# A change to a kernel

A Trainium2 kernel in raw Bass. Each change is traced through the code before it is run; then its result is given, and at the end why.

## The inputs

The reference program's inputs, by name, type and shape:

~~~text
x: float32 [16, 128, 256]
fside_S2_0: float32 [128]
ctx_2048: float32 [16, 128, 256]
L0_xattn_k: float32 [16, 256]
L0_ffn_gate_w: float32 [16, 256]
L0_ffn_w_gate_up: float32 [16, 256, 352]
L0_ffn_w_down: float32 [16, 176, 256]
L0_ffn_shared_gate_up: float32 [256, 704]
L0_ffn_shared_down: float32 [352, 256]
L1_xattn_ssm_kernel: float32 [16, 256]
L1_xattn_D: float32 [16]
L1_ffn_ln_w: float32 [256]
L1_ffn_ff_ln_w: float32 [256]
L1_ffn_wq: float32 [256, 2048]
L1_ffn_wk: float32 [256, 512]
L1_ffn_wv: float32 [256, 512]
L1_ffn_wo: float32 [2048, 256]
L1_ffn_wg: float32 [256, 16]
L1_ffn_w1: float32 [16, 256, 256]
L1_ffn_w3: float32 [16, 256, 256]
L1_ffn_w2: float32 [16, 256, 256]
~~~

## The kernel

This version passes the check below. Parts that the changes do not touch are left out, as marked.

~~~python
from contextlib import ExitStack
import numpy as np
import concourse.bass as bass
from concourse import mybir
F32 = mybir.dt.float32
I32 = mybir.dt.int32
U32 = mybir.dt.uint32
ALU = mybir.AluOpType
ACT = mybir.ActivationFunctionType
AX = mybir.AxisListType
P = 128
NB = 16
D = 256
EPS = 1e-5
MH = 16
MD = 8
# ... lines 17 to 19 left out
KROWS = [88, 128]
SI = 352
SCH = [128, 128, 96]
QH, KH, HD = 32, 8, 64
QCH = 6
EROWS = NB * P + P
DUMMY = E * EROWS
XROWS = DUMMY + P
XCOLS = D + E + 1
NTOK = NB * P
TILES = [NTOK * k // P + E for k in TOPK]
TMAX = max(TILES) + 4
def ds(start, size):
    return bass.ds(start, size)
def program(nc, x, ctx, conv_k, skip, gate_t, gu, dn, sgu, sdn, dvec, lnw, fflnw,
            wq, wk, wv, wo, wg, w1, w3, w2, cos, sin, out):
    es = ExitStack()
    with es:
        def sb(name, shape, dt=F32):
            return es.enter_context(nc.sbuf_tensor(name, shape, dt))
        def sem(name):
            return es.enter_context(nc.semaphore(name))
        PS = es.enter_context(nc.psum_tensor("PS", [P, 8, 512], F32))
        X = sb("X", [P, NB, D])
        WREG = sb("WREG", [P, 24576])
        WOR = sb("WOR", [P, 16 * D])
        SCR = sb("SCR", [P, 17600])
        ident = sb("ident", [P, P])
# ... lines 48 to 53 stand in the diff
        token_id = sb("token_id", [P, NB], I32)
        zrow = sb("zrow", [P, XCOLS])
        skip_s = sb("skip_s", [P, 2])
        wg_s = sb("wg_s", [P, 2, E])
        st6 = sb("st6", [P, NB, 6])
# ... lines 59 to 64 stand in the diff
        mcum = sb("mcum", [P, 5, E])
        tab = sb("tab", [1, 5 * TMAX // 2 + 1 + E], I32)
        cnt_s = sb("cnt_s", [P, 6, E])
        tau = sb("tau", [P, 1])
        n_pair = sb("n_pair", [1, 1], I32)
        cnt_i = sb("cnt_i", [P, 2 * E], I32)
        CONSTS = 15
        ENDS = 2 * TMAX + 1
        PACKED = 2 * TMAX + 1 + E
        def packed(eng, i):
            pk = eng.value_load(tab[0:1, ds(i + PACKED, 1)], min_val=0, max_val=E ** 3 - 1)
            return pk % E, (pk // E) % E, pk // (E * E)
        def carve(region, at, *dims, parts=P):
            n = int(np.prod(dims))
            v = region[0:parts, at:at + n]
            if len(dims) == 2:
                v = v.rearrange("p (a b) -> p a b", a=dims[0])
            elif len(dims) == 3:
                v = v.rearrange("p (a b c) -> p a b c", a=dims[0], b=dims[1])
            elif len(dims) == 4:
                v = v.rearrange("p (a b c d) -> p a b c d", a=dims[0], b=dims[1], c=dims[2])
            return v
        GU = carve(WREG, 0, 2, E, 2 * INTER[0])
        DN = carve(WREG, 11264, 2, E, D, parts=88)
        SGU = carve(WREG, 19456, 2, 2 * SI)
        SDN = carve(WREG, 20864, 3, D)
        GT0 = carve(WREG, 21632, 2, E)
        W13 = carve(WREG, 0, 2, E, 2 * INTER[1])
        W2 = carve(WREG, 16384, 2, E, D)
        WQ = carve(WREG, 16384, 2, QH * HD)
        WK = carve(WREG, 20480, 2, KH * HD)
        WV = carve(WREG, 21504, 2, KH * HD)
        WO = carve(WOR, 0, 16, D)
        cT = carve(SCR, 0, 2, NB, P)
        vT = carve(SCR, 4096, 2, NB, P)
# ... lines 100 to 106 stand in the diff
        gtmp = [carve(WOR, 3072 + 512 * u, 2, D) for u in range(2)]
        hTa = carve(SCR, 4096, 2, NB * P)
        HR0 = [carve(SCR, 8192 + 4 * XCOLS * u, 4, XCOLS) for u in range(2)]
        sgT = carve(WOR, 0, 3, 4 * P)
        aTg = carve(WOR, 12 * P, 3, 4 * P)
        R_AT = [16384, 17240]
        def route_bufs(at, nb, k):
            r = {}
            for name, dims in (("LG", (nb, E)), ("TV", (nb, 8)), ("EX", (nb, E)), ("TIF", (nb, k)),
                               ("OH", (nb, k, E)), ("M", (nb, E)), ("EM", (nb, E)), ("DEN", (nb,)),
                               ("RD", (nb,)), ("RK", (nb, E)), ("RS", (nb, E)), ("PR", (nb, k, E)), ("PF", (nb, k))):
                n = int(np.prod(dims))
                r[name] = carve(SCR, at, *dims)
                at += n
            return r
        RB = [route_bufs(R_AT[0], 4, 2), route_bufs(R_AT[1], 1, 4)]
        TI = [sb("TI0", [P, 4, 8], U32), sb("TI1", [P, 1, 8], U32)]
        POS0 = [sb(f"POS0{u}", [P, 4, 2], I32) for u in range(2)]
        POS1 = sb("POS1", [P, 1, 4], I32)
        o = 11200
        xt = [carve(SCR, o + 280 * u, XCOLS) for u in range(2)]; o += 560
        xTt = [carve(SCR, o + 256 * u, 2, P) for u in range(2)]; o += 512
        sg = [carve(SCR, o + 256 * u, 256) for u in range(2)]; o += 512
        am = [carve(SCR, o + 256 * u, 256) for u in range(2)]; o += 512
        aTt = carve(SCR, o, 2, P); o += 256
        yt = [carve(SCR, o + 256 * u, D) for u in range(2)]; o += 512
        meta = [carve(SCR, o + 20 * u, E + 1) for u in range(2)]; o += 40
        ids = [sb(f"row_tokens{u}", [P, 1], I32) for u in range(2)]
# ... lines 135 to 153 left out
        kTd = carve(SCR, o, KH, P); o += KH * P
        Vs = carve(SCR, o, 2, KH * HD); o += 2 * KH * HD
        SM = [[carve(SCR, o + 1024 * i + 512 * par, 4, P) for par in range(2)] for i in range(2)]
        o += 2048
        PT = [carve(SCR, o + 512 * par, 4, P) for par in range(2)]; o += 1024
        On = carve(SCR, o, 512); o += 512
        OT = carve(SCR, o, 16, P); o += 16 * P
        mx = [carve(SCR, o + 8 * i, 2, 4) for i in range(2)]; o += 16
        nbias = [carve(SCR, o + 8 * i, 2, 4) for i in range(2)]; o += 16
        rs = [carve(SCR, o + 8 * i, 2, 4) for i in range(2)]; o += 16
        rinv = [carve(SCR, o + 8 * i, 2, 4) for i in range(2)]; o += 16
        h2T = carve(SCR, o, 2, P); o += 2 * P
        HR1 = carve(SCR, o, 1, XCOLS); o += XCOLS
        assert o <= R_AT[1]
        toe = [nc.dram_tensor(f"toeplitz{n}", [MH, P, D], F32, kind="Internal") for n in range(2)]
        xs = [nc.dram_tensor(f"rows_by_expert{n}", [XROWS, XCOLS], F32, kind="Internal") for n in range(2)]
        acc = [nc.dram_tensor(f"stream{n}", [NTOK + P, D], F32, kind="Internal") for n in range(2)]
        consts = sem("consts_made")
        x_in, misc_in = [sem(f"x{q}_in") for q in range(4)], sem("misc_in")
        toe_out = [sem(f"toeplitz{n}_out") for n in range(2)]
        ws_in, we_in = sem("shared_weights_in"), sem("expert_weights_in")
        wd_in, wr_in, w2_in = sem("w13_in"), sem("attention_weights_in"), sem("w2_in")
        wo_in = sem("wo_in")
        d_in = sem("attention_tables_in")
        call_in = [sem(f"ctx_rows{n}_in") for n in range(2)]
        t_in = [sem(f"toeplitz{u}_in") for u in range(4)]
        dve_seq = sem("dve_seq")
# ... lines 181 to 186 stand in the diff
        kv_ready, y_full, z_ready, dl_ready = sem("kv_ready"), sem("y_full"), sem("z_ready"), sem("delta_ready")
        dt_full, x_done = sem("dt_full"), sem("x_done")
        h_ready = [sem(f"h_ready{n}") for n in range(2)]
        ht_full = sem("ht_full")
        ht_taken = sem("ht_taken")
        lg_full = sem("logits_full")
        lg_taken = sem("logits_taken")
        m_ready = [sem(f"picks_ready{n}") for n in range(2)]
        rk_full = sem("rank_full")
        rk_taken = [sem(f"rank_taken{n}") for n in range(2)]
        ex_in = [sem(f"gate_shifted{n}") for n in range(2)]
        ex_out = [sem(f"gate_exp{n}") for n in range(2)]
        row_ready = [sem(f"row_ready{n}") for n in range(2)]
        pos_ready = [sem(f"pos_ready{n}") for n in range(2)]
        scattered0 = [sem(f"scattered0_{u}") for u in range(2)]
        scattered1 = sem("scattered1")
        cnt_full = [sem(f"count_full{n}") for n in range(2)]
        tab_ready = [sem(f"tables_ready{n}") for n in range(2)]
        ends_ready = [sem(f"ends_ready{n}") for n in range(2)]
        tile_ready = [sem(f"tile_columns_ready{n}") for n in range(2)]
        tile_full = [sem(f"tile_rows_full{n}") for n in range(2)]
        pad_act = sem("padding_in_by_act")
        pad_in = [sem(f"padding_in{n}") for n in range(2)]
        acc_in = [sem(f"stream_out{n}") for n in range(2)]
        up_full, sg_ready, at_ready, dn_full, dn_taken = (
            sem("shared_up_full"), sem("shared_silu"), sem("shared_act"), sem("shared_down_full"),
            sem("shared_down_taken"))
# ... lines 214 to 229 left out
        def need(eng, s, v):
            if isinstance(v, int) and v <= 0:
                return
            eng.wait_ge(s, v)
        def settle(eng, s):
            eng.sem_inc(s, 1)
# ... lines 236 to 240 left out
            def link(self, ins):
                self.k += 1
                ins.then_inc(self.s, 1)
                self.eng.wait_ge(self.s, self.value())
# ... lines 245 to 263 left out
        def steps(eng, body, chain=None, per=0):
            for b in (-1, 0, 1):
                body(b)
            with eng.Fori(2, NB - 2) as b:
# ... lines 268 to 276 left out
        def _(sp):
            def toeplitz(n, i, u):
                h = i * 4 + u
                if n or not isinstance(i, int):
                    sp.wait_ge(y_full, h * 2 + (32 * n - 2))
# ... lines 282 to 284 left out
            def mix(n):
# ... lines 286 to 308 left out
                with sp.Fori(1, 4) as i:
# ... lines 310 to 320 left out
            def pads(n, last):
                sp.wait_ge(ends_ready[n], 1)
                with sp.Fori(0, last) as e:
                    r = sp.value_load(tab[0:1, ds(e + ENDS, 1)], min_val=0, max_val=DUMMY)
                    sp.dma_start(xs[n][ds(r, P), :], zrow[:]).then_inc(pad_in[n], 16)
            def moe(n, pad_count, between):
                m = ML[n]
                for s in ([scattered1] if n else scattered0):
# ... lines 329 to 340 left out
                with sp.Fori(0, pairs) as i:
# ... lines 342 to 348 left out
            sp.dma_start(skip_s[:, 0:1], skip.rearrange("(p a) -> p a", a=1)).then_inc(misc_in, 16)
            dv = dvec.rearrange("(p a) -> p a", a=1)
            dsrc = bass.AP(tensor=dv.tensor, offset=dv.offset, ap=[[1, MH], [0, MD], [1, 1]])
            sp.dma_start(skip_s[:, 1:2], dsrc).then_inc(misc_in, 16)
# ... lines 353 to 366 left out
            sp.dma_start(CALL, ctx.rearrange("b p l -> p b l")).then_inc(call_in[1], 16)
# ... lines 368 to 374 left out
            with sp.Fori(0, NB - 1) as b:
# ... lines 376 to 386 left out
        def _(pool):
# ... lines 388 to 392 left out
                pool.wait_ge(consts, made[0])
            mk(g.memset(zrow[:], 0.0))
            mk(g.memset(ones[:], 1.0))
            mk(g.memset(ident[:], 0.0))
            mk(g.affine_select(out=ident[:], in_=ident[:], compare_op=ALU.not_equal, fill=1.0, base=0,
                               pattern=[[-1, P]], channel_multiplier=1))
            mk(g.affine_select(out=tri[:], in_=ones[:], compare_op=ALU.is_gt, fill=0.0, base=0,
                               pattern=[[1, P]], channel_multiplier=-1))
            mk(g.affine_select(out=group[:], in_=ones[:], compare_op=ALU.is_ge, fill=0.0, base=0,
                               pattern=[[-MD, MH], [0, MD]], channel_multiplier=1))
            mk(g.affine_select(out=group[:], in_=group[:], compare_op=ALU.is_ge, fill=0.0, base=MD - 1,
                               pattern=[[MD, MH], [0, MD]], channel_multiplier=-1))
            mk(g.iota(iota_e[:], pattern=[[1, E]], base=0, channel_multiplier=0,
                      allow_small_or_imprecise_dtypes=True))
            mk(g.iota(row_e[:], pattern=[[EROWS, E]], base=0, channel_multiplier=0,
                      allow_small_or_imprecise_dtypes=True))
            mk(g.memset(le_e[:], 1.0))
            mk(g.affine_select(out=le_e[:], in_=le_e[:], compare_op=ALU.is_ge, fill=0.0, base=0,
                               pattern=[[1, E], [-1, E]], channel_multiplier=0))
            mk(g.iota(token_id[:], pattern=[[P, NB]], base=0, channel_multiplier=1))
            mk(g.iota(zrow[:, D + E:XCOLS].bitcast(I32), pattern=[[0, 1]], base=NTOK, channel_multiplier=1))
            mk(g.memset(mhalf[:], -0.5))
            mk(g.iota(tau[:], pattern=[[0, 1]], base=0, channel_multiplier=P, allow_small_or_imprecise_dtypes=True))
            assert made[0] == CONSTS
            def root(rnd, dst):
                pool.wait_ge(ve_ready, rnd + 1)
                g.tensor_tensor(dst, VE, mhalf[:], ALU.pow).then_inc(rstd_ready, 1)
# ... lines 420 to 438 stand in the diff
                settle(pool, pool_settled)
                for j in range(j_count):
                    for k in range(TOPK[n]):
                        g.indirect_dma_start(
                            out=xs[n][:, :], out_offset=bass.IndirectOffsetOnAxis(ap=pos[:, j, k:k + 1], axis=0),
                            in_=rows[:, j, :], in_offset=None).then_inc(done, 16)
            def moe(n):
                m = ML[n]
                pool.sem_inc(m["ok"], 2)
                pool.wait_ge(acc_in[n], (16 if n else 4) * 16 + 16)
                pool.wait_ge(tab_ready[n], 1)
                pairs = pool.value_load(tab[0:1, 2 * TMAX:2 * TMAX + 1], min_val=1, max_val=TILES[n] // 2 + 1)
                with pool.Fori(0, pairs) as i:
                    for u in range(2):
                        t = i * 2 + u
                        pool.wait_ge(m["id"], t + 1)
                        pool.wait_ge(m["y"], t + 1)
                        settle(pool, pool_settled)
                        settle(pool, pool_settled)
                        g.indirect_dma_start(
                            out=acc[n][:, :], out_offset=bass.IndirectOffsetOnAxis(
                                ap=ids[u][:], axis=0),
                            in_=yt[u], in_offset=None, compute_op=ALU.add).then_inc(added[n], 16)
                        pool.wait_ge(added[n], t * 16 + 16)
                        pool.sem_inc(m["ok"], 1)
                pool.wait_ge(m["act"], pairs * 2 + 2)
                pool.wait_ge(m["xt_ready"], pairs * 2 + 2)
                pool.wait_ge(m["meta"], pairs * 2 + 2)
                pool.sem_inc(moe_done[n], 1)
            def rope(p, n):
                if n == 0:
                    need(pool, td_full, turned(p, 2, -1))
                pool.wait_ge(rope_taken, p * 5 + (n + 1))
                if n:
                    q = Qr[:, (n - 1) * 512:n * 512]
                    g.tensor_tensor(q, q, Bt[n % 2], ALU.add).then_inc(rp_ready, 1)
                else:
                    def twice(v):
                        return v.rearrange("p (g d) -> p g d", g=KH).unsqueeze(2).to_broadcast([P, KH, 2, HD])
                    g.tensor_tensor(Kd, twice(KA), twice(Bt[0]), ALU.add).then_inc(rp_ready, 1)
# ... lines 479 to 486 left out
            if True:
# ... lines 488 to 494 left out
                def body(b):
# ... lines 496 to 499 left out
                    if there(b - 2):
                        scatter(1, b - 2, 1, POS1, HR1, scattered1)
# ... lines 502 to 510 left out
        def _(act):
            a = nc.scalar
            act.dma_start(CALL, ctx.rearrange("b p l -> p b l")).then_inc(call_in[0], 16)
            for n in range(2):
                k0 = conv_k[n * MH:n * MH + 1, P:P + 1]
                src = bass.AP(tensor=k0.tensor, offset=k0.offset, ap=[[P + D, MH], [-1, P], [1, D]])
                act.dma_start(toe[n][:, :, :], src).then_inc(toe_out[n], 16)
            act.sem_inc(vt_taken, 2)
            def mix(n):
                with act.Fori(0, NB // 2) as i:
                    for u in range(2):
# ... lines 522 to 524 left out
                        if n == 0:
                            a.copy(cT[:, :, ds(b, 1), :].rearrange("p k b s -> p k (b s)"), src[:, 1])
# ... lines 527 to 531 left out
            def ffn0():
                def silu(s, c):
                    act.wait_ge(up_full, 3 * s + c + 1)
                    need(act, at_ready, 3 * s + c - 2)
# ... lines 536 to 551 left out
            def moe(n):
# ... lines 553 to 559 left out
                def silu(t, u):
                    act.wait_ge(m["up_full"], t + 1)
                    need(act, m["act"], t)
# ... lines 563 to 568 left out
                with act.Fori(0, pairs) as i:
# ... lines 570 to 576 left out
            def side_copy(b, k, dst, cols, waits=()):
                act.wait_ge(side_full, side(b, k))
                for s, v in waits:
                    need(act, s, v)
# ... lines 581 to 607 left out
            if True:
# ... lines 609 to 640 left out
                act.wait_ge(ends_ready[1], 1)
                with act.Fori(E // 2, E) as e:
                    r = act.value_load(tab[0:1, ds(e + ENDS, 1)], min_val=0, max_val=DUMMY)
                    act.dma_start(xs[1][ds(r, P), :], zrow[:]).then_inc(pad_act, 16)
                moe(1)
        @block.tensor
        def _(pe):
            mm, tr = nc.tensor.matmul, nc.tensor.transpose
            pe.sem_inc(vt_full, 2)
            pe.sem_inc(y_full, 4)
            pe.wait_ge(consts, CONSTS)
            def mix(n):
                if n == 0:
                    pe.wait_ge(call_in[0], 16)
                def turn(b, u):
                    pe.wait_ge(vt_taken, b + (NB * n + 1))
                    if n == 0:
                        for k in range(2):
                            tr(PS[:, u, D + k * P:D + (k + 1) * P], CALL[:, b, k * P:(k + 1) * P], ident[:])
                    pe.wait_ge(v_ready, b + (NB * n + 1))
                    for k in range(2):
                        ins = tr(PS[:, u, k * P:(k + 1) * P], Vb[u][:, k * P:(k + 1) * P], ident[:])
                    ins.then_inc(vt_full, 1)
                if n == 0:
                    for b in range(NB):
                        turn(b, b % 2)
                else:
# ... lines 668 to 682 stand in the diff
                        pe.wait_ge(t_in[u], i * 16 + (MH // 4 * 16 * n + 16))
                        for blk in range(2):
                            pe.wait_ge(kv_ready, h * 2 + (32 * n + blk + 1))
                            pe.wait_ge(z_ready, h * 2 + (32 * n + blk + 1))
                            for half in range(2):
                                bank = PS[:, 4 * (u % 2) + 2 * blk + half, :]
                                c = slice(512 * half, 512 * half + 512)
                                if blk:
                                    mm(bank, TZ[u][:, P:D], kv[u % 2][0][:, c], start=True, stop=False)
                                ins = mm(bank, TZ[u][:, 0:P], kv[u % 2][blk][:, c], start=(blk == 0), stop=True)
                            ins.then_inc(y_full, 1)
                pe.wait_ge(z_ready, 4 + 32 * (n + 1))
                pe.wait_ge(dl_ready, 2 + 32 * (n + 1))
                for p in range(8):
                    for q in range(4):
                        ins = tr(PS[:, p, q * P:(q + 1) * P], dT[:, q % 2, 2 * p + q // 2, :], ident[:])
                    ins.then_inc(dt_full, 1)
            def rank(n, nb, bank, cols, full):
                mm(bank[:, 0:cols], tri[:], RB[n]["M"].rearrange("p b e -> p (b e)"), start=True, stop=False)
                mm(bank[:, 0:cols], ones[:], mcum[:, 0:nb, :].rearrange("p b e -> p (b e)"),
                   start=False, stop=True).then_inc(full, 1)
            def ffn0():
                pe.wait_ge(ws_in, 64)
                for g in range(6):
                    s = g - 2
                    if g < 4:
                        for j in range(4):
                            pe.wait_ge(h_ready[0], 4 * g + j + 1)
                            if j == 0:
                                need(pe, lg_taken, g)
                            elif j == 1:
                                need(pe, rk_taken[0], g)
# ... lines 715 to 722 left out
                    if g < 4:
                        pe.wait_ge(ht_taken, 4 * g + 4)
                        for j in range(4):
                            b = 4 * g + j
                            for k in range(2):
                                ins = mm(PS[:, 6, j * E:(j + 1) * E], hTa[:, k, b * P:(b + 1) * P], GT0[:, k, :],
# ... lines 729 to 742 left out
                    if s >= 0:
                        pe.wait_ge(at_ready, 3 * s + 3)
                        for j in range(4):
                            if j % 2 == 0:
                                need(pe, dn_taken, 2 * s - 1 + j // 2)
                            for c in range(3):
                                r = SCH[c]
                                ins = mm(PS[:, 4 + j // 2, (j % 2) * D:(j % 2 + 1) * D],
# ... lines 751 to 753 left out
            def up(s, c):
                need(pe, at_ready, 3 * s + c - 1)
                r = SCH[c]
                for half in range(2):
                    for k in range(2):
                        c0 = half * SI + c * P
                        ins = mm(PS[0:r, 2 * ((3 * s + c) % 2) + half, :], SGU[:, k, c0:c0 + r],
                                 hTa[:, k, 4 * P * s:4 * P * (s + 1)], start=(k == 0), stop=(k == 1))
                ins.then_inc(up_full, 1)
            def count(n):
                mm(PS[:, 7, 0:E], ones[:], mcum[:, 0, :], start=True, stop=True).then_inc(cnt_full[n], 1)
# ... lines 765 to 769 left out
            def moe(n):
# ... lines 771 to 781 left out
                def ups(t, u, e):
                    pe.wait_ge(m["xt_ready"], t + 1)
                    need(pe, m["act"], t)
                    for k in range(2):
                        ins = mm(PS[:, 2 + u, 0:2 * inter], xTt[u][:, k, :],
                                 up[:, k, ds(e, 1), :].rearrange("p e j -> p (e j)"), start=(k == 0), stop=(k == 1))
                    ins.then_inc(m["up_full"], 1)
                pe.sem_inc(m["down_full"], 1)
                pe.sem_inc(m["t2_full"], 1)
# ... lines 791 to 798 left out
                with pe.Fori(0, pairs) as i:
                    e = packed(pe, i)
                    for u in range(2):
# ... lines 802 to 811 left out
                        for k in range(2):
                            ins = mm(PS[:, 6 + u, 0:D], aTt[0:kr, k, :],
# ... lines 814 to 816 left out
            def side_turn(b, k, src, s, v, n):
                pe.wait_ge(s, v)
                need(pe, side_taken, side(b, k - 1))
# ... lines 820 to 822 left out
            def proj(p, c):
                if c == 0:
                    need(pe, rope_taken, p * 5)
                elif c == 1:
                    need(pe, v_taken, p)
                elif c == 4:
                    need(pe, wo_taken, p - 1)
# ... lines 830 to 832 left out
                for k in range(2):
                    ins = mm(PS[:, 2 if c in (0, 4) else 3, :], hT[:, k, :], w[:, k, :], start=(k == 0), stop=(k == 1))
                ins.then_inc(proj_full, 1)
            def q_t(b, i, p):
                c = (i - 1) % 4
                pe.wait_ge(rp_ready, p * 5 + (c + 2))
                need(pe, ta_taken, turned(b, 2 * i + 1))
                need(pe, td_taken, turned(b, 2 * i + 1))
# ... lines 841 to 846 left out
            def score(b, i):
# ... lines 848 to 850 left out
                need(pe, sm_taken, b * 8 + 2 * i)
                for r in range(8):
# ... lines 853 to 855 left out
                    ins = mm(PS[:, par, q * P:(q + 1) * P], qT[rows, h // 2, :], kTd[rows, h // 4, :],
# ... lines 857 to 859 left out
            def p_t(b, i):
                pe.wait_ge(ex_ready, b * 4 + i)
                need(pe, ta_taken, turned(b, 2 * i))
                need(pe, td_taken, turned(b, 2 * i))
# ... lines 864 to 867 left out
            def pv(b, i, p):
# ... lines 869 to 872 left out
                need(pe, o_taken, b * 4 + (i - 1))
                for r in range(8):
                    g = (8 * ((i - 1) % 4) + r) // 4
                    ins = mm(PS[:, 6, r * HD:(r + 1) * HD], PT[r % 2][:, r // 2, :],
# ... lines 877 to 879 left out
            def w_o(b, half):
# ... lines 881 to 883 left out
                for t in range(8 * half, 8 * half + 8):
                    ins = mm(PS[:, 2, 0:D], OT[:, t, :], WO[:, t, :], start=(t == 0), stop=(t == 15))
                if half:
                    ins.then_inc(wo_full, 1)
            def logits(b):
                need(pe, side_taken, side(b, 2))
                for k in range(2):
                    ins = mm(PS[:, 7, 0:E], h2T[:, k, :], wg_s[:, k, :], start=(k == 0), stop=(k == 1))
                ins.then_inc(side_full, 1)
            def rank1(b):
                pe.wait_ge(m_ready[1], b - 1)
                need(pe, side_taken, side(b, 4))
# ... lines 896 to 903 left out
            if True:
# ... lines 905 to 907 left out
                def body(b):
                    for i in range(4):
# ... lines 910 to 935 left out
                        if i == 3 and there(b - 1):
                            side_turn(b, 8, HR1[:, 0, 0:D], row_feat, b, 2)
# ... lines 938 to 949 left out
        @block.vector
        def _(dve):
            v = nc.vector
            ch = Chain(dve, dve_seq)
            dve.sem_inc(g_taken, 2)
            dve.sem_inc(g_res, 2)
            dve.sem_inc(z_ready, 4)
            dve.sem_inc(dl_ready, 2)
            dve.wait_ge(consts, CONSTS)
            def ln_stats(rnd, arrived=None):
                for q in range(4):
                    if arrived is not None:
                        dve.wait_ge(arrived[q], 16)
                    with dve.Fori(4 * q, 4 * q + 4) as b:
                        v.bn_stats(st6[:, ds(b, 1), :].rearrange("p b f -> p (b f)"),
                                   X[:, ds(b, 1), :].rearrange("p b l -> p (b l)")).then_inc(st_done, 1)
                dve.wait_ge(st_done, NB * (rnd + 1))
                ch.link(v.tensor_tensor(s12[:], st6[:, :, 1:3], st6[:, :, 4:6], ALU.add))
                ch.link(v.tensor_tensor(dd, st6[:, :, 1], st6[:, :, 4], ALU.subtract))
                ch.link(v.tensor_scalar(MEAN, s12[:, :, 0], 0.5, None, ALU.mult))
                ch.link(v.tensor_tensor(dd, dd, dd, ALU.mult))
                ch.link(v.tensor_scalar(M2, s12[:, :, 1], 1.0 / D, None, ALU.mult))
                ch.link(v.scalar_tensor_tensor(out=VAR, in0=dd, scalar=0.25, in1=M2, op0=ALU.mult, op1=ALU.add))
                v.tensor_scalar(VE, VAR, EPS, None, ALU.add).then_inc(ve_ready, 1)
                dve.wait_ge(rstd_ready, rnd + 1)
            def mix(n):
                post = cT if n == 0 else vT
# ... lines 977 to 995 stand in the diff
                        dve.wait_ge(g_full, p + (8 * n + 1))
                        dve.wait_ge(g_res, p + (8 * n + 1))
                        v.tensor_tensor(gtmp[u], PS[:, 2 + u, :].rearrange("p (b l) -> p b l", b=2),
                                        CALL[:, ds(p * 2, 2), :], ALU.mult).then_inc(g_taken, 1)
                        dve.wait_ge(g_taken, p + (8 * n + 3))
                        xp = X[:, ds(p * 2, 2), :]
                        v.tensor_tensor(xp, xp, gtmp[u], ALU.add).then_inc(g_res, 1)
                dve.wait_ge(vt_taken, 2 + NB * (n + 1))
                dve.wait_ge(g_full, 8 * (n + 1))
                dve.wait_ge(g_res, 8 * (n + 1) + 2)
                with dve.Fori(0, MH // 2) as i:
                    for u in range(2):
                        h = i * 2 + u
                        for blk in range(2):
                            dve.wait_ge(y_full, h * 2 + (32 * n + blk + 5))
                            dve.wait_ge(dl_ready, h * 2 + (32 * n + blk + 1))
                            a = post[:, blk, :, ds(h * MD, MD)].unsqueeze(3).to_broadcast([P, NB, MD, MD])
                            y = PS[:, 4 * u + 2 * blk:4 * u + 2 * blk + 2, :].rearrange(
                                "p k (b i j) -> p (k b) i j", i=MD, j=MD)
                            v.tensor_tensor(zb[blk].rearrange("p (b i j) -> p b i j", i=MD, j=MD), y, a, ALU.mult)\
                                .then_inc(z_ready, 1)
                        for blk in range(2):
                            dve.wait_ge(z_ready, h * 2 + (32 * n + blk + 5))
                            v.tensor_reduce(dT[:, blk, :, ds(h * MD, MD)],
                                            zb[blk].rearrange("p (b i j) -> p b j i", i=MD, j=MD),
                                            AX.X, ALU.add).then_inc(dl_ready, 1)
                for p in range(8):
                    dve.wait_ge(dt_full, 8 * n + p + 1)
                    xp = X[:, 2 * p:2 * p + 2, :].rearrange("p b l -> p (b l)")
                    v.tensor_tensor(xp, xp, PS[:, p, :], ALU.add).then_inc(x_done, 1)
            def picks(n, nb, r):
                R, k = RB[n], TOPK[n]
                for j in range(nb):
# ... lines 1029 to 1032 left out
                v.tensor_tensor(R["EX"], R["LG"], R["TV"][:, :, 0:1].to_broadcast([P, nb, E]),
                                ALU.subtract).then_inc(ex_in[n], 1)
                ch.link(v.tensor_copy(R["TIF"], TI[n][:, :, 0:k]))
                ch.link(v.tensor_tensor(
                    R["OH"], iota_e[:].unsqueeze(1).unsqueeze(1).to_broadcast([P, nb, k, E]),
                    R["TIF"].unsqueeze(3).to_broadcast([P, nb, k, E]), ALU.is_equal))
                ch.link(v.tensor_reduce(R["M"], R["OH"].rearrange("p b k e -> p b e k"), AX.X, ALU.add))
                for j in range(nb):
                    ins = v.tensor_tensor(mcum[:, j + 1, :], mcum[:, j, :], R["M"][:, j, :], ALU.add)
# ... lines 1042 to 1044 left out
            def places(n, nb, bank, r, rows, pos):
                R, k = RB[n], TOPK[n]
                dve.wait_ge(ex_out[n], r + 1)
                ch.link(v.tensor_tensor(R["EM"], R["EX"], R["M"], ALU.mult))
                ch.link(v.tensor_reduce(R["DEN"], R["EX"] if n == 0 else R["EM"], AX.X, ALU.add))
                ch.link(v.reciprocal(R["RD"], R["DEN"]))
                v.tensor_tensor(rows[:, :, D:D + E], R["EM"], R["RD"].unsqueeze(2).to_broadcast([P, nb, E]),
                                ALU.mult).then_inc(row_ready[n], 1)
                if n == 0:
                    dve.wait_ge(rk_full, r + 1)
                ch.link(v.tensor_tensor(R["RK"], bank.rearrange("p (b e) -> p b e", e=E),
                                        row_e[:].unsqueeze(1).to_broadcast([P, nb, E]), ALU.add))
                v.tensor_copy(mcum[:, 0, :], mcum[:, nb, :]).then_inc(rk_taken[n], 1)
                ch.link(v.tensor_tensor(R["PR"], R["OH"], R["RK"].unsqueeze(2).to_broadcast([P, nb, k, E]),
                                        ALU.mult))
                ch.link(v.tensor_reduce(R["PF"], R["PR"], AX.X, ALU.add))
                v.tensor_copy(pos[:], R["PF"]).then_inc(pos_ready[n], 1)
            def ffn0():
                ch.link(v.memset(mcum[:, 0, :], 0.0))
                ln_stats(1)
                def rows(g):
                    need(dve, scattered0[g % 2], g // 2 * (16 * 8))
                    H = HR0[g % 2]
                    for j in range(4):
                        b = 4 * g + j
                        v.tensor_copy(H[:, j, D + E:XCOLS].bitcast(I32), token_id[:, b:b + 1])
                        v.tensor_scalar(H[:, j, 0:D], X[:, b, :], MEAN[:, b:b + 1], RSTD[:, b:b + 1],
                                        ALU.subtract, ALU.mult).then_inc(h_ready[0], 1)
                def gated(s, c):
                    dve.wait_ge(up_full, 3 * s + c + 1)
                    dve.wait_ge(sg_ready, 3 * s + c + 1)
                    need(dve, dn_full, 2 * s)
                    r = SCH[c]
                    v.tensor_tensor(aTg[0:r, c, :], sgT[0:r, c, :], PS[0:r, 2 * ((3 * s + c) % 2) + 1, :], ALU.mult)\
                        .then_inc(at_ready, 1)
                rows(0)
                for g in range(6):
# ... lines 1082 to 1102 left out
                    if s >= 0:
                        for q in range(2):
                            dve.wait_ge(dn_full, 2 * s + q + 1)
                            xp = X[:, 4 * s + 2 * q:4 * s + 2 * q + 2, :].rearrange("p b l -> p (b l)")
                            v.tensor_tensor(xp, xp, PS[:, 4 + q, :], ALU.add).then_inc(dn_taken, 1)
            def ends(n):
# ... lines 1109 to 1111 left out
                ch.link(v.tensor_tensor(ec, cnt, row_e[:], ALU.add))
                v.tensor_copy(tab[0:1, ENDS:ENDS + E], ec[0:1, :]).then_inc(ends_ready[n], 1)
                ch.link(v.tensor_scalar(cnt_i[:, 0:E], cnt, float(P - 1), None, ALU.add))
# ... lines 1115 to 1117 left out
                ch.link(v.tensor_tensor(lep, le_e[:], pad.unsqueeze(1).to_broadcast([P, E, E]), ALU.mult))
                ch.link(v.tensor_reduce(end, lep, AX.X, ALU.add))
                ch.link(v.tensor_scalar(dg, pad, -1.0, float(EROWS), ALU.mult, ALU.add))
                ch.link(v.tensor_tensor(tcmp[:, 0, :], tau[:].to_broadcast([P, E]), end, ALU.is_ge))
                ch.link(v.tensor_tensor(tcmp[:, 1, :], tcmp[:, 0, :], dg, ALU.mult))
                ch.link(v.tensor_reduce(ter[:, 0:1], tcmp[:, 0, 0:E - 1], AX.X, ALU.add))
                ch.link(v.tensor_reduce(ter[:, 1:2], tcmp[:, 1, :], AX.X, ALU.add))
                ch.link(v.tensor_tensor(ter[:, 1:2], ter[:, 1:2], tau[:], ALU.add))
                v.tensor_scalar(ter[:, 1:2], ter[:, 1:2], float(DUMMY), None, ALU.min).then_inc(tile_ready[n], 1)
                ch.link(v.tensor_scalar(n_pair[:], end[0:1, E - 1:E], float(P), None, ALU.add))
                ch.link(v.tensor_scalar(tab[0:1, 2 * TMAX:2 * TMAX + 1], n_pair[:], 8, None, ALU.arith_shift_right))
            def tiles(n):
# ... lines 1130 to 1134 left out
                ch.link(v.scalar_tensor_tensor(out=pk, in0=e2[:, 1:n2 + 1, 0], scalar=float(E), in1=e2[:, 0:n2, 1],
                                               op0=ALU.mult, op1=ALU.add))
                ch.link(v.scalar_tensor_tensor(out=pk, in0=pk, scalar=float(E), in1=e2[:, 0:n2, 0],
                                               op0=ALU.mult, op1=ALU.add))
                v.tensor_copy(tab[0:1, PACKED:PACKED + n2], pk).then_inc(tab_ready[n], 1)
            def moe(n):
# ... lines 1141 to 1145 left out
                def act_of(t, u, e):
                    dve.wait_ge(m["meta"], t + 1)
                    dve.wait_ge(m["silu"], t + 1)
                    need(dve, m["t2_full"], t)
                    v.scalar_tensor_tensor(out=am[u][:, 0:inter], in0=sg[u][:, 0:inter],
                                           scalar=meta[u][:, ds(e, 1)], in1=PS[:, 2 + u, inter:2 * inter],
                                           op0=ALU.mult, op1=ALU.mult).then_inc(m["act"], 1)
                dve.sem_inc(m["at"], 2)
                dve.sem_inc(m["act"], 1)
# ... lines 1155 to 1159 left out
                with dve.Fori(0, pairs) as i:
# ... lines 1161 to 1173 left out
            def front(b, turned_h):
                xb = X[:, ds(b, 1), :].rearrange("p b l -> p (b l)")
                xd = XD[:, ds(b % 4, 1), :].rearrange("p b l -> p (b l)")
                ch.link(v.tensor_scalar(xd, xb, MEAN[:, ds(b, 1)], RSTD[:, ds(b, 1)], ALU.subtract, ALU.mult))
                need(dve, side_full, turned_h)
                v.scalar_tensor_tensor(out=Hd, in0=xd, scalar=RMS[:, ds(b, 1)], in1=lnw_s, op0=ALU.mult, op1=ALU.mult)\
                    .then_inc(h_ready[1], 1)
                v.tensor_tensor(xb, xb, xd, ALU.add).then_inc(f_res, 1)
            def rope(p, n):
                dve.wait_ge(proj_full, p * 6 + (n + 1 if n < 4 else 6))
                need(dve, rp_ready, p * 5 + (n - 1 if n > 1 else 0))
# ... lines 1185 to 1189 left out
                v.tensor_tensor(dst, bank.rearrange("p (h d) -> p h d", h=8),
                                cos_s.unsqueeze(1).to_broadcast([P, 8, HD]), ALU.mult)
                v.tensor_tensor(bt[:, :, 0, :], ps[:, :, 1, :],
                                sin_s[:, 0:H2].unsqueeze(1).to_broadcast([P, 8, H2]), ALU.mult)
                v.tensor_tensor(bt[:, :, 1, :], ps[:, :, 0, :],
                                sin_s[:, H2:HD].unsqueeze(1).to_broadcast([P, 8, H2]), ALU.mult)\
# ... lines 1196 to 1201 left out
            def masked(b, i):
                for par in range(2):
                    dve.wait_ge(s_full, b * 8 + (2 * i + par + 1))
                    settle(dve, dve_settled)
                    for q in range(4):
                        ins = v.tensor_tensor_reduce(SM[i % 2][par][:, q, :], PS[:, par, q * P:(q + 1) * P], maskneg,
                                                     1.0, -3e38, ALU.add, ALU.max, mx[i % 2][:, par, q:q + 1])
                    ins.then_inc(sm_taken, 1)
                dve.wait_ge(sm_taken, b * 8 + (2 * i + 2))
                v.tensor_scalar(nbias[i % 2], mx[i % 2], -(HD ** -0.5), None, ALU.mult).then_inc(nb_ready, 1)
            def p_t(b, i):
                dve.wait_ge(td_full, turned(b, 2 * i + 1))
                v.tensor_copy(PT[1], PS[:, 5, :].rearrange("p (r q) -> p r q", r=4)).then_inc(td_taken, 1)
                j = (i - 1) % 2
                dve.wait_ge(ex_ready, b * 4 + i)
                v.reciprocal(rinv[j], rs[j]).then_inc(ri_ready, 1)
            def o_norm(b, i):
                dve.wait_ge(pv_full, b * 4 + i)
                dve.wait_ge(ri_ready, b * 4 + i)
                o4 = PS[:, 6, :].rearrange("p (q a d) -> p q a d", q=4, a=2)
                d4 = On.rearrange("p (q a d) -> p q a d", q=4, a=2)
                r4 = rinv[(i - 1) % 2].rearrange("p a q -> p q a").unsqueeze(3).to_broadcast([P, 4, 2, HD])
                v.tensor_tensor(d4, o4, r4, ALU.mult).then_inc(o_taken, 1)
            def post(b):
                dve.wait_ge(wo_full, b + 1)
                dve.wait_ge(f_res, b + 1)
                xb = X[:, ds(b, 1), :].rearrange("p b l -> p (b l)")
                xd = XD[:, ds(b % 4, 1), :].rearrange("p b l -> p (b l)")
# ... lines 1230 to 1241 stand in the diff
            mix(0)
            ffn0()
            moe(0)
            mix(1)
            if True:
                ch.link(v.memset(mcum[:, 0, :], 0.0))
                dve.wait_ge(d_in, 64)
                dve.wait_ge(consts, CONSTS + 2)
                ln_stats(3)
                ch.link(v.tensor_tensor(dd, RSTD, RSTD, ALU.mult))
                ch.link(v.tensor_tensor(dd, dd, VAR, ALU.mult))
                v.tensor_scalar(VE, dd, EPS, None, ALU.add).then_inc(ve_ready, 1)
                dve.wait_ge(rstd_ready, 5)
                front(0, 0)
                def body(b):
                    for i in range(4):
                        prev = b if i else b - 1
                        coming = b + 1 if i else b
                        if i == 3 and there(b - 1):
                            post(b - 1)
                        if there(b):
                            masked(b, i)
                        if i == 0 and there(b + 1):
                            rope(b + 1, 0)
                        if i == 3 and there(b - 1):
                            row(b - 1)
                        if there(prev):
                            p_t(b, i)
# ... lines 1270 to 1278 left out
                        if i == 1 and there(b - 2):
                            dve.wait_ge(side_taken, side(b, 5))
                            places(1, 1, RB[1]["RS"].rearrange("p b e -> p (b e)"), b - 2, HR1, POS1)
# ... lines 1282 to 1295 left out
def kernel(x, fside_S2_0, ctx_2048, L0_xattn_k, L0_ffn_gate_w, L0_ffn_w_gate_up, L0_ffn_w_down,
# ... lines 1297 to 1303 left out
    kernels = np.concatenate([np.zeros((2 * MH, P), kernels.dtype), kernels], axis=1)
# ... lines 1305 to 1318 left out
~~~

## The check

Each version is built for the chip and then run in the instruction-level simulator with its race detector on. The run must end, and the outputs must be finite and agree with the reference within bounds. A version can fail by a data race, a semaphore race, a deadlock, NaN or inf, wrong values, a read of memory that it has not written, or a refusal by the build. The simulator fills memory that was never written with NaN and refuses most reads of bytes that still belong to an earlier tile.

## Change 1, to the kernel above

~~~diff
--- before.py
+++ after.py
@@ -48,6 +48,7 @@
         tri = sb("tri", [P, P])
         ones = sb("ones", [P, P])
         group = sb("group", [P, P])
+        group_s = sb("group_s", [P, P])
         iota_e = sb("iota_e", [P, E])
         row_e = sb("row_e", [P, E])
         le_e = sb("le_e", [P, E, E])
@@ -59,6 +60,7 @@
         lnv = sb("lnv", [P, 8, NB])
         s2, dd, MEAN, M2, VAR, VE, RSTD, RMS = (lnv[:, q, :] for q in range(8))
         s12 = sb("s12", [P, NB, 2])
+        squares = sb("squares", [P, D])
         X2 = sb("X2", [P, D])
         mhalf = sb("mhalf", [P, NB])
         rms = sb("rms", [P, 3])
@@ -100,7 +102,8 @@
         dT = carve(SCR, 8192, 2, NB, P)
         U = carve(SCR, 8192, NB, D)
         CALL = carve(SCR, 12288, NB, D)
-        kv = [[carve(SCR, 12288 + 2048 * u + 1024 * blk, 1024) for blk in range(2)] for u in range(2)]
+        kv = [[carve(WREG, 22528 + 1024 * blk, 1024) for blk in range(2)],
+              [carve(SCR, 12288 + 1024 * blk, 1024) for blk in range(2)]]
         zb = [carve(WOR, 1024 * blk, 1024) for blk in range(2)]
         TZ = [carve(WOR, 2048 + 256 * u, D) for u in range(4)]
         Vb = [carve(SCR, 16384 + 256 * u, D) for u in range(2)]
@@ -181,6 +184,7 @@
         dve_settled, pool_settled = sem("dve_settled"), sem("pool_settled")
         st_done, ve_ready, rstd_ready = sem("stats_done"), sem("variance_ready"), sem("rstd_ready")
         rq_ready, rr_ready = sem("square_ready"), sem("rms_ready")
+        gs_ready = sem("group_scaled")
         v_ready, u_ready = sem("v_ready"), sem("u_ready")
         vt_full, vt_taken = sem("vt_full"), sem("vt_taken")
         g_full, g_taken, g_res = sem("g_full"), sem("g_taken"), sem("g_res")
@@ -420,19 +424,31 @@
             def root1(b):
                 pool.wait_ge(rq_ready, b + 1)
                 g.tensor_tensor(rms[:, 2:3], rms[:, 1:2], mhalf[:, 0:1], ALU.pow).then_inc(rr_ready, 1)
+            pool.sem_inc(u_ready, 2)
             def mix(n):
                 pre = vT if n == 0 else cT
+                pool.wait_ge(call_in[n], 16)
+                with pool.Fori(0, NB // 2) as i:
+                    for u in range(2):
+                        b = i * 2 + u
+                        pool.wait_ge(v_ready, b + (NB * n + 1))
+                        g.tensor_tensor(U[:, ds(b, 1), :].rearrange("p b l -> p (b l)"), Vb[u],
+                                        CALL[:, ds(b, 1), :].rearrange("p b l -> p (b l)"), ALU.mult)\
+                            .then_inc(u_ready, 1)
                 pool.wait_ge(vt_taken, 2 + NB * (n + 1))
+                def products(h, u):
+                    pool.wait_ge(y_full, h * 2 + (32 * n + 2))
+                    for blk in range(2):
+                        a = pre[:, blk, :, ds(h * MD, MD)].unsqueeze(3).to_broadcast([P, NB, MD, MD])
+                        c = cT[:, blk, :, ds(h * MD, MD)].unsqueeze(2).to_broadcast([P, NB, MD, MD])
+                        g.tensor_tensor(kv[u][blk].rearrange("p (b i j) -> p b i j", b=NB, i=MD), a, c,
+                                        ALU.mult).then_inc(kv_ready, 1)
+                products(0, 0)
                 pool.wait_ge(g_taken, 2 + 8 * (n + 1))
-                with pool.Fori(0, MH // 2) as i:
+                products(1, 1)
+                with pool.Fori(1, MH // 2) as i:
                     for u in range(2):
-                        h = i * 2 + u
-                        pool.wait_ge(y_full, h * 2 + (32 * n + 2))
-                        for blk in range(2):
-                            a = pre[:, blk, :, ds(h * MD, MD)].unsqueeze(3).to_broadcast([P, NB, MD, MD])
-                            c = cT[:, blk, :, ds(h * MD, MD)].unsqueeze(2).to_broadcast([P, NB, MD, MD])
-                            g.tensor_tensor(kv[u][blk].rearrange("p (b i j) -> p b i j", b=NB, i=MD), a, c,
-                                            ALU.mult).then_inc(kv_ready, 1)
+                        products(i * 2 + u, u)
             def scatter(n, rounds, j_count, pos, rows, done):
                 pool.wait_ge(pos_ready[n], rounds + 1)
                 pool.wait_ge(row_ready[n], rounds + 1)
@@ -668,15 +684,15 @@
                     with pe.Fori(0, NB // 2) as i:
                         for u in range(2):
                             turn(i * 2 + u, u)
+                pe.wait_ge(gs_ready, n + 1)
                 with pe.Fori(0, 4) as i:
                     for u in range(2):
                         p = i * 2 + u
-                        pe.wait_ge(u_ready, p * 2 + (NB * n + 2))
+                        pe.wait_ge(u_ready, p * 2 + (NB * n + 4))
                         pe.wait_ge(g_taken, p + (8 * n + 1))
-                        mm(PS[:, 2 + u, :], group[:], U[:, ds(p * 2, 2), :].rearrange("p b l -> p (b l)"),
+                        mm(PS[:, 2 + u, :], group_s[:], U[:, ds(p * 2, 2), :].rearrange("p b l -> p (b l)"),
                            start=True, stop=True).then_inc(g_full, 1)
                 pe.wait_ge(vt_taken, 2 + NB * (n + 1))
-                pe.wait_ge(g_taken, 2 + 8 * (n + 1))
                 with pe.Fori(0, MH // 4) as i:
                     for u in range(4):
                         h = i * 4 + u
@@ -977,19 +993,15 @@
                 ln_stats(2 * n, x_back if n else x_in)
                 if n == 0:
                     dve.wait_ge(misc_in, 48)
-                dve.wait_ge(call_in[n], 16)
+                v.tensor_scalar(group_s[:], group[:], skip_s[:, n:n + 1], None, ALU.mult).then_inc(gs_ready, 1)
                 with dve.Fori(0, NB // 2) as i:
                     for u in range(2):
                         b = i * 2 + u
                         xb = X[:, ds(b, 1), :].rearrange("p b l -> p (b l)")
                         dve.wait_ge(vt_full, b + (NB * n + 1))
+                        dve.wait_ge(u_ready, b + (NB * n + 1))
                         v.tensor_scalar(Vb[u], xb, MEAN[:, ds(b, 1)], RSTD[:, ds(b, 1)], ALU.subtract, ALU.mult)\
                             .then_inc(v_ready, 1)
-                        dve.wait_ge(v_ready, b + (NB * n + 1))
-                        v.scalar_tensor_tensor(out=U[:, ds(b, 1), :].rearrange("p b l -> p (b l)"), in0=Vb[u],
-                                               scalar=skip_s[:, n:n + 1],
-                                               in1=CALL[:, ds(b, 1), :].rearrange("p b l -> p (b l)"),
-                                               op0=ALU.mult, op1=ALU.mult).then_inc(u_ready, 1)
                 with dve.Fori(0, 4) as i:
                     for u in range(2):
                         p = i * 2 + u
@@ -1230,12 +1242,12 @@
                 v.tensor_tensor(xb, xb, PS[:, 2, 0:D], ALU.add)
                 v.tensor_tensor(X2[:], xd, PS[:, 2, 0:D], ALU.add).then_inc(wo_taken, 1)
                 dve.wait_ge(wo_taken, b + 1)
-                need(dve, scattered1, b * 64)
                 settle(dve, dve_settled)
-                ch.link(v.tensor_tensor_reduce(HR1[:, 0, 0:D], X2[:], X2[:], 1.0 / D, 0.0, ALU.mult, ALU.add, rms[:, 0:1]))
+                ch.link(v.tensor_tensor_reduce(squares[:], X2[:], X2[:], 1.0 / D, 0.0, ALU.mult, ALU.add, rms[:, 0:1]))
                 v.tensor_scalar(rms[:, 1:2], rms[:, 0:1], EPS, None, ALU.add).then_inc(rq_ready, 1)
             def row(b):
                 dve.wait_ge(rr_ready, b + 1)
+                need(dve, scattered1, b * 64)
                 v.tensor_copy(HR1[:, 0, D + E:XCOLS].bitcast(I32), token_id[:, ds(b, 1)])
                 v.scalar_tensor_tensor(out=HR1[:, 0, 0:D], in0=X2[:], scalar=rms[:, 2:3], in1=fflnw_s,
                                        op0=ALU.mult, op1=ALU.mult).then_inc(row_feat, 1)
~~~

### Trace

1. The diff, in order.
- Adds SBUF tensors `group_s` (512 bytes a partition) and `squares` (1024 bytes).
- Moves `kv[0]` from SCR to WREG 22528..24576. `kv[1]` moves to SCR 12288..14336.
- Adds semaphore `gs_ready`.
- Pool: `sem_inc(u_ready, 2)`, a new U product loop, and `products(0, 0)` ahead of the `g_taken` wait; the other products follow it.
- PE: waits `gs_ready`, raises the `u_ready` threshold by 2, uses `group_s`, and drops `pe.wait_ge(g_taken, 2 + 8 * (n + 1))` before the Toeplitz loop.
- Vector: drops the `call_in` wait and the U product, makes `group_s`, and waits on `u_ready` before writing `Vb`.
- `post` squares into `squares`; the `scattered1` wait moves to `row`.

2. Who else uses the new `kv[0]` bytes? From the carves, E = 16 and D = 256. SDN ends at 21632 and GT0 at 21664. WQ covers 16384..20480, WK 20480..21504, and WV 21504..22528. W13 ends at 16384. Only W2 (16384..24576) overlaps, and W2 also lies over WQ, WK and WV, which the attention after `mix(1)` needs. No weight that is live in either mix covers 22528..24576. The exact W2 load is among left-out lines.

3. Can `kv[1]` overwrite context that is still needed? SCR 12288..14336 is CALL for blocks 0..7. Pool writes `kv[1]` first in `products(1, 1)`, after `pool.wait_ge(g_taken, 2 + 8 * (n + 1))`. Vector adds 2 at the start and 8 a mix, so this threshold means that all eight `gtmp` reads of CALL are complete. Each needed `g_full`, hence the U products that also read CALL. PE's CALL transposes precede the last `vt_taken`. This closes.

4. Does the U handshake count correctly? Start is 2. Vector at b = 0 waits 1, at b = 1 waits 2, and at b = 2 waits 3, which is U of block 0, the last reader of `Vb[0]`. At b = 15 it waits 16, which means 14 products, so block 13 has left `Vb[1]`. PE at p = 0 waits 4, meaning blocks 0 and 1; at p = 7 it waits 18, meaning all 16. In mix 1 the thresholds rise by NB = 16 and the same holds. Pool waits `v_ready` b + 1 for its input. No cycle forms: Vector waits for work two blocks back.

5. Is the scaling moved correctly? Before, U carried `skip_s` on its partition. Now the lhsT row of the same contraction partition carries it: `group[:]` times `skip_s[:, n:n + 1]`. The sum over partitions is the same apart from rounding. `skip_s` is covered by `misc_in` 48, and `group` by `consts`. PE waits `gs_ready` n + 1. Rewriting `group_s` in mix 1 follows Vector's wait for all `g_full` of mix 0, so the old reads are done.

6. Vector still reads CALL in `gtmp` without its own `call_in` wait. It waits `g_full`; PE waited `u_ready`; Pool waited `call_in[n]` before its products. The load is ordered through that chain.

7. What did the removed PE wait protect? The gate matmuls write `PS[:, 2 + u, :]`, banks 2 and 3, and Vector reads them in `v.tensor_tensor(gtmp[u], PS[:, 2 + u, :]...)`, incrementing `g_taken`. PE's last wait in that loop is at p = 7: `g_taken >= 8` for n = 0. With the initial 2, only six reads, p = 0..5, are proven. Reads p = 6 (bank 2) and p = 7 (bank 3) remain open.

8. Which banks come next? For h = 0, `bank = PS[:, 4 * (u % 2) + 2 * blk + half, :]` gives banks 0 and 1 for blk 0, and banks 2 and 3 for blk 1. The question is whether some other wait before blk 1 covers the reads.
- `vt_taken >= 18` speaks for ScalarE's copies in the turning phase.
- `t_in[0] >= 16` speaks for a Toeplitz DMA. SP's `toeplitz` waits `y_full` at most in its printed lines; lines 282 to 284 are left out.
- `z_ready >= 2` is met by `dve.sem_inc(z_ready, 4)`.
- `kv_ready >= 2` comes from Pool's two products in `products(0, 0)`.

9. Does `products(0, 0)` itself follow the gate reads? Pool's waits before it are `call_in[0]`, `v_ready` up to 16, `vt_taken >= 18` and `y_full >= 2`, which PE's initial 4 meets. The `g_taken` wait stands one line after. Vector raises `v_ready` for its last block before it enters the gate loop, so nothing there reaches p = 6 or 7. Thus kv_ready reaches 2 with no dependence on them.

10. By hand: PE issues gate p = 7 once `g_taken` is 8. Vector may be waiting on `g_full` 7 or be inside its p = 6 read of bank 2. PE goes on to h = 0, writes banks 0 and 1, then starts bank 2 with `start=True`. No semaphore holds it until `g_taken` 9 or 10. The same holds for bank 3 and p = 7. Pool's product may usually take long enough, but that is timing and not order. In mix 1 the PE threshold is 16 of 18, `z_ready` already stands at 36 against 34, and `kv_ready` 34 again comes from the early product. The hole repeats. The Trainium skill's PSUM page says that a TensorE write and a VectorE access in one bank and quadrant at once raise a collision, and that the hardware does not arbitrate.

11. Is h = 1 affected? It waits `kv_ready >= 3`, produced after Pool's `g_taken` wait, and it uses banks 4 to 7. It is safe; the hole is h = 0, blk 1 alone.

12. Does the `post` change hold? `squares` is written only by the linked reduction and replaces a dead write to HR1. `row(b)` waits `scattered1 >= b * 64`, four scatters of 16 per earlier block, before it writes either part of HR1. The wait still stands ahead of the first rewrite. This closes.

13. Space: the growth is 1536 bytes a partition. The large regions X, WREG, WOR and SCR take 50368 words, 201472 bytes; the small tensors are not added up here, so no total is formed.

14. The handshakes, the scaling and the HR1 move hold. The fault is the unordered pair in steps 8 to 10: PE's h = 0, blk 1 writes to banks 2 and 3 against Vector's gate reads p = 6 and 7. It exists in both mixes and is met first in `mix(0)`. The values may well come out right by timing, but the race detector should object. The forecast is a data race on PSUM.

Verdict before the run: it fails with a data race (chance of passing: 10 in 100).

### Result

The version failed with a data race.

~~~text
PsumBankConflict: PSUM bank conflict (core 0): PE WRITE(PS) and the earlier DVE READ(PS) both use PSUM bank 2, partitions 0-31, and nothing orders them: the earlier instruction is DVE instruction #53 and engine PE is only synchronized with DVE instructions through #51.
Prior Instruction I-4654 : DVE TensorTensor out=[dt.float32@WOR_set+3072:[[4096, 128], [1, 512]]] in=[dt.float32@PS_set+1024:[[4096, 128], [1, 512]], dt.float32@SCR_set:R[DVE_tmp_4663][[17600, 128], [1, 512]]] op=AluOpType.mult  update:S[g_taken]++1
Current Instruction I-2254 :  PE Matmult wait:S[z_ready]>=R[PE_tmp_2250] out=[dt.float32@PS_set+1024:[[4096, 128], [1, 512]]] in=[dt.float32@WREG_set+22528:[[24576, 128], [1, 512]], dt.float32@WOR_set+2176:[[4096, 128], [1, 128]]] start_tensor_calc=True stop_tensor_calc=False tile_size=(128, 128) tile_position=(0, 0) 
~~~

## Trying a fix

Steps 7 to 10 found this fault. DVE #53 is the gate read p = 6 of bank 2; #51 is read p = 5, proven by `g_taken >= 8`; the PE write is h = 0, blk 1. Blk 1 needs all eight reads ordered, and waiting there keeps blk 0 and `products(0, 0)` early.

~~~diff
--- before.py
+++ after.py
@@ -701,4 +701,6 @@
                             pe.wait_ge(kv_ready, h * 2 + (32 * n + blk + 1))
                             pe.wait_ge(z_ready, h * 2 + (32 * n + blk + 1))
+                            if blk:
+                                pe.wait_ge(g_taken, 2 + 8 * (n + 1))
                             for half in range(2):
                                 bank = PS[:, 4 * (u % 2) + 2 * blk + half, :]
~~~

At 10 in mix 0 and 18 in mix 1, the wait proves reads p = 6 and 7 before PE touches banks 2 and 3; blk 0 stays in banks 0 and 1. All eight gate matmuls are issued before it, so Vector can always reach the count and no cycle forms. Later heads find it met. What remains is a fault further on, such as a left-out load of WREG over `kv[0]` or of CALL, which the early stop could have hidden. Chance of passing: 86 in 100.

The patched version passed the check.

The run confirms that the wait ahead of blk 1 closes the conflict in both mixes and that the check meets no second fault; the patched version was not run on a chip. It cures the fault and keeps the early `products(0, 0)` and blk 0 of h = 0. It gives up a little overlap: half 0 writes bank 2 only, yet waits for the bank 3 read as well. Restoring the deleted wait before the loop would also order blk 1, but would hold blk 0 back.

## Why change 1 failed

The deciding rule is the one that the message enforces: two engines on one PSUM bank and quadrant need an order. Before the change, PE's wait for all eight gate reads, and Pool's like wait ahead of every product, supplied it. The Trainium skill's PSUM page says that real overlap raises `PSUM_COLLISION` and that colliding readers mostly get wrong data, so on a chip the result can be harmed when the accesses coincide. It would also be wrong if PE's write landed before the gate read, since Vector would then read the Toeplitz product in place of the gate sum.

The trace in hindsight. The forecast was right. Step 7 decided it, counting `g_taken` 8 as six reads, and steps 8 and 9 showed that `kv_ready`, `z_ready`, `vt_taken` and `y_full` do not fill the gap.

One aside needs correction: step 4 calls Pool's U product "the last reader of `Vb[0]`". PE also transposes `Vb[u]`, in no fixed order with Pool; Vector's separate wait on `vt_full`, primed with 2, covers that reader.

The message settles bank 2 in one mix. Bank 3 and the repeat in mix 1 follow from the same counts but were not run to a report. Step 8 rested partly on left-out lines of `toeplitz`, step 2 on the unseen W2 load, and step 13 formed no total. The message bears out step 8, since the printed write stayed unordered behind those waits. The pass of the patched version, with these parts unchanged, supports step 2 and shows that the tensors fit.

To carry over. When a producer is hoisted above a wait and the consumer's own copy of that wait is deleted, recount, for the first trips, which reads of each PSUM bank the remaining thresholds prove complete, subtracting the initial increments.
